# A change to a kernel

A Trainium2 kernel in raw Bass. Each change is traced through the code before it is run; then its result is given, and at the end why.

## The inputs

From the reference program:

~~~python
kernel_name = 'mk_adj_resnorm_d2_adj_512_52d435'
~~~

The reference program's inputs, by name, type and shape:

~~~text
x: float32 [128, 128, 512]
adj: int32 [128, 128, 128]
L0_gnn_W1: float32 [512, 1024]
L0_gnn_att_src1: float32 [4, 256]
L0_gnn_att_dst1: float32 [4, 256]
L0_gnn_b1: float32 [1024]
L0_gnn_W2: float32 [1024, 512]
L0_gnn_att_src2: float32 [1, 512]
L0_gnn_att_dst2: float32 [1, 512]
L0_gnn_b2: float32 [512]
L1_gnn_W: float32 [512, 512]
L1_gnn_a: float32 [1024, 1]
~~~

## The kernel

This version passes the check below. Parts that the changes do not touch are left out, as marked.

~~~python
from contextlib import ExitStack
import concourse.bass as bass
from concourse import mybir
F32 = mybir.dt.float32
F32R = mybir.dt.float32r
BF16 = mybir.dt.bfloat16
I32 = mybir.dt.int32
ALU = mybir.AluOpType
ACT = mybir.ActivationFunctionType
AX = mybir.AxisListType
P = 128
MASKED = -9e15
SLOPE = 0.2
EPS = 1e-5
def resnorm_gat_kernel(nc, x, x_t, adj_t, w1, a_src1, a_dst1, b1, w2, a_src2, a_dst2, b2, w3, a3, out):
    B, N, D = x.shape
    H, F = a_src1.shape
    HF = H * F
    assert N == P and D % P == 0 and F == 256 and D == 512
    KT1, KT2, KT3 = D // P, HF // P, D // P
    C1 = HF + 2 * H
    C1P = C1 // 3
    C2 = D + 4
# ... lines 24 to 26 left out
    LOOP_FROM, LOOP_TO, STEPS = 6, B - 4, B + 4
    with ExitStack() as ctx:
        def sb(name, shape, dt=F32):
            return ctx.enter_context(nc.sbuf_tensor(name, shape, dt))
        def sem(name):
            return ctx.enter_context(nc.semaphore(name))
        ident = sb("ident", [P, P])
        ident_b = sb("ident_b", [P, P], BF16)
        not_eye = sb("not_eye", [P, P], BF16)
        w1_hi, w1_lo = sb("w1_hi", [P, KT1, C1], F32R), sb("w1_lo", [P, KT1, C1], F32R)
        w2_hi, w2_lo = sb("w2_hi", [P, KT2, C2], F32R), sb("w2_lo", [P, KT2, C2], F32R)
        w3_hi, w3_lo = sb("w3_hi", [P, KT3, C2], F32R), sb("w3_lo", [P, KT3, C2], F32R)
        b1_rows = sb("b1_rows", [P, C1])
        b2_rows = sb("b2_rows", [P, D])
        w_raw = sb("w_raw", [P, 2, C1])
        xt = sb("xt", [P, 2, D])
        xt_hi, xt_lo = sb("xt_hi", [P, 2, D], F32R), sb("xt_lo", [P, 2, D], F32R)
        x_in, x_b2 = sb("x_in", [P, 2, D]), sb("x_b2", [P, 2, D])
        adj = sb("adj", [P, 2, N], I32)
        mask0, mask1 = sb("mask0", [P, 2, N], BF16), sb("mask1", [P, 2, N], BF16)
        mask_t = sb("mask_t", [P, N], BF16)
        att1, att2, att3 = sb("att1", [P, 2 * H]), sb("att2", [P, 2]), sb("att3", [P, 2])
        xl = sb("xl", [P, C1])
# ... lines 50 to 55 left out
        neg, ex, h = sb("neg", [P, HF]), sb("ex", [P, HF]), sb("h", [P, HF])
# ... lines 57 to 71 left out
        relu3, x1_relu3, y3 = sb("relu3", [P, D]), sb("x1_relu3", [P, D]), sb("y3", [P, D])
        res = sb("res", [P, 2, D])
        ln2, ln3 = sb("ln2", [P, 16]), sb("ln3", [P, 16])
        wide = ctx.enter_context(nc.psum_tensor("wide", [P, 3, 512], F32))
        pair = ctx.enter_context(nc.psum_tensor("pair", [P, 2, 512], F32))
        heads = ctx.enter_context(nc.psum_tensor("heads", [P, 2, 512], F32))
        score = ctx.enter_context(nc.psum_tensor("score", [P, 512], F32))
        vectors_in, bias_in = sem("vectors_in"), sem("bias_in")
        raw_in, xt_in, x_in_s, adj_in, res_out = (
            [sem(f"{n}_{c}") for c in range(2)] for n in ("raw_in", "xt_in", "x_in_s", "adj_in", "res_out"))
        ident_zero, ident_made, consts_made = sem("ident_zero"), sem("ident_made"), sem("consts_made")
        raw_pads, product_used, raw_att, w_hi_made, w_lo_made = sem("raw_pads"), sem("product_used"), sem("raw_att"), sem("w_hi_made"), sem("w_lo_made")
        (xt_hi_s, xt_lo_s, x_b2_s, mask_t_s, mask0_s, mask1_s) = map(
            sem, ("xt_hi_s", "xt_lo_s", "x_b2_s", "mask_t_s", "mask0_s", "mask1_s"))
        (xw1_s, bcast1_s, pt1_s, av1_s, ht_s) = map(sem, ("xw1_s", "bcast1_s", "pt1_s", "av1_s", "ht_s"))
        (hw2_s, bcast2_s, pt2_s, av2_s, x1t_s) = map(sem, ("hw2_s", "bcast2_s", "pt2_s", "av2_s", "x1t_s"))
        (xw3_s, bcast3_s, av3_s) = map(sem, ("xw3_s", "bcast3_s", "av3_s"))
        (att1_s, xl_s, xl_hi_s, xl_lo_s) = map(sem, ("att1_s", "xl_s", "xl_hi_s", "xl_lo_s"))
# ... lines 90 to 101 left out
                  "rden3_s", "p3_hi_s", "p3_lo_s"))
        (relu3_s, x1_relu3_s, y3_s, bn3_s, mv3_s, ve3_s, lnv3_s, guess3_s, step3_s, factor3_s, rstd3_s, res_s) = map(
            sem, ("relu3_s", "x1_relu3_s", "y3_s", "bn3_s", "mv3_s", "ve3_s", "lnv3_s", "guess3_s", "step3_s",
                  "factor3_s", "rstd3_s", "res_s"))
        def live(g):
            return not isinstance(g, int) or 0 <= g < B
        def wait(eng, s, g, per=1, short=0):
            if not isinstance(g, int) or g >= 0:
                eng.wait_ge(s, g * per + (per - short))
        def wait_dma(eng, s, g, c):
            if not isinstance(g, int) or g >= 0:
                eng.wait_ge(s[c], 8 * g + (16 - 8 * c))
        def run(eng, step):
            for i in range(LOOP_FROM):
                step(i, i % 2)
            with eng.Fori(LOOP_FROM, LOOP_TO, 2) as i:
                step(i, 0)
                step(i + 1, 1)
            for i in range(LOOP_TO, STEPS):
                step(i, i % 2)
        def weight_tiles():
            for kt in range(KT1):
                yield "w1", kt, C1, w1_hi[:, kt, :], w1_lo[:, kt, :], w1
            for kt in range(KT2):
                yield "w2", kt, C2, w2_hi[:, kt, :], w2_lo[:, kt, :], w2
            for kt in range(KT3):
                yield "w3", kt, C2, w3_hi[:, kt, :], w3_lo[:, kt, :], w3
        TILES = KT1 + KT2 + KT3
        a_src1_rows, a_dst1_rows = h, neg
        a2_rows, a3_rows = res, x1
        block = ctx.enter_context(nc.Block())
        @block.sync
        def _(sp):
            def rows(v, n):
                return v.unsqueeze(0).broadcast_to([P, n])
            sp.dma_start(a_src1_rows[:, :], rows(a_src1.rearrange("h f -> (h f)"), HF)).then_inc(vectors_in, 16)
            sp.dma_start(a_dst1_rows[:, :], rows(a_dst1.rearrange("h f -> (h f)"), HF)).then_inc(vectors_in, 16)
            sp.dma_start(a2_rows[:, 0, :], rows(a_src2.rearrange("h f -> (h f)"), D)).then_inc(vectors_in, 16)
            sp.dma_start(a2_rows[:, 1, :], rows(a_dst2.rearrange("h f -> (h f)"), D)).then_inc(vectors_in, 16)
            sp.dma_start(a3_rows[:, :, :].rearrange("p a b -> p (a b)"), rows(a3.rearrange("f o -> (f o)"), 2 * D)).then_inc(vectors_in, 16)
            for t, (_n, kt, cols, _hi, _lo, src) in enumerate(weight_tiles()):
                if t >= 2:
                    sp.wait_ge(w_hi_made, t - 1)
                    sp.wait_ge(w_lo_made, t - 1)
                n = src.shape[1]
                sp.dma_start(w_raw[:, t % 2, 0:n], src[kt * P:(kt + 1) * P, :]).then_inc(raw_in[t % 2], 16)
                if t == 1:
                    sp.dma_start(b1_rows[:, 0:HF], rows(b1, HF)).then_inc(bias_in, 16)
                    sp.dma_start(b2_rows[:, :], rows(b2, D)).then_inc(bias_in, 16)
            def load_xt(g, c):
                if live(g):
                    wait(sp, xt_hi_s, g - 2)
                    wait(sp, xt_lo_s, g - 2)
                    sp.dma_start(xt[:, c, :], x_t[g]).then_inc(xt_in[c], 16)
            def load_x(g, c):
                if live(g):
                    wait(sp, x_b2_s, g - 2)
                    sp.dma_start(x_in[:, c, :], x[g]).then_inc(x_in_s[c], 16)
            def load_adj(g, c):
                if live(g):
                    wait(sp, mask_t_s, g - 2)
                    wait(sp, mask1_s, g - 2)
                    sp.dma_start(adj[:, c, :], adj_t[g]).then_inc(adj_in[c], 16)
            def step(i, c):
                if isinstance(i, int) and i == 0:
                    for g in range(2):
                        load_xt(g, g)
                    load_adj(0, 0)
                load_x(i, c)
                load_xt(i + 2, c)
                load_adj(i + 1, 1 - c)
                g = i - 4
                if live(g):
                    wait(sp, res_s, g)
                    sp.dma_start(out[g], res[:, c, :]).then_inc(res_out[c], 16)
            run(sp, step)
            for c in range(2):
                sp.wait_ge(res_out[c], 16 * (B // 2))
        @block.tensor
        def _(pe):
            pe.wait_ge(consts_made, 1)
            def split_matmul(dst, k, kts, lhs, rhs, last=None):
                n = 0
                for a, b in ((0, 0), (0, 1), (1, 0)):
# ... lines 186 to 189 left out
                return mm
            def xw1(g, c, kts):
                if not live(g):
                    return
                if kts[0] == 0:
                    if isinstance(g, int) and g == 0:
                        pe.wait_ge(w_hi_made, KT1)
                        pe.wait_ge(w_lo_made, KT1)
                    wait(pe, xt_hi_s, g)
                    wait(pe, xt_lo_s, g)
                    wait(pe, wh_s, g - 3)
                    wait(pe, p2_lo_s, g - 2)
                for k in kts:
                    mm = split_matmul(
# ... lines 204 to 208 left out
                    mm.then_inc(xw1_s, 1)
            def hw2(g, kts):
                if not live(g):
                    return
                if kts[0] == 0:
                    if isinstance(g, int) and g == 0:
                        pe.wait_ge(w_hi_made, KT1 + KT2)
                        pe.wait_ge(w_lo_made, KT1 + KT2)
                    wait(pe, y2_s, g - 1)
                    wait(pe, z3_s, g - 2)
                    wait(pe, top3_s, g - 2)
                for k in kts:
                    if k in (0, KT2 // 2):
                        half = 1 if k == 0 else 0
# ... lines 223 to 230 left out
                    mm.then_inc(hw2_s, 1)
            def xw3(g, kts):
                if not live(g):
                    return
                if kts[0] == 0:
                    if isinstance(g, int) and g == 0:
                        pe.wait_ge(w_hi_made, TILES)
                        pe.wait_ge(w_lo_made, TILES)
                    wait(pe, x1_hi_s, g)
                    wait(pe, x1_lo_s, g)
                    if not isinstance(g, int) or g + 2 < B:
                        wait(pe, xl_s, g + 2)
                for k in kts:
                    mm = split_matmul(
# ... lines 245 to 248 left out
                if kts[-1] == KT3 - 1:
                    mm.then_inc(xw3_s, 1)
            def spread(dst, col, mask, n, done):
                for k in range(n):
                    pe.matmul(dst[:, k * N:(k + 1) * N], col[:, k:k + 1].broadcast_to([P, P]), ident[:, :],
                              is_transpose=True, start=(k == 0), stop=False, skip_group_check=True)
                pe.matmul(dst[:, 0:n * N].rearrange("p (k s) -> p k s", k=n), ident_b[:, :],
                          mask.unsqueeze(1).broadcast_to([P, n, N]), start=False, stop=True,
                          skip_group_check=True).then_inc(done, 1)
            def bcast1(g, c):
                if live(g):
# ... lines 260 to 263 left out
            def bcast2(g, c):
                if live(g):
                    wait(pe, att2_s, g)
                    wait(pe, x1_lo_s, g - 1)
                    spread(wide[:, 2, :], att2, mask0[:, c, :], 1, bcast2_s)
# ... lines 269 to 279 left out
            def pt2(g):
                if live(g):
                    wait(pe, p2_s, g)
                    pe.transpose(wide[:, 2, 0:N], p2[:, :], ident[:, :]).then_inc(pt2_s, 1)
# ... lines 284 to 310 left out
            def av_wide(dst, p_hi, p_lo, v_hi, v_lo, done):
                for n, (a, b) in enumerate(((p_hi, v_hi), (p_hi, v_lo), (p_lo, v_hi))):
                    mm = pe.matmul(dst, a[:, :], b[:, 0:D], start=(n == 0), stop=(n == 2))
                mm.then_inc(done, 1)
# ... lines 315 to 339 left out
            def step(i, c):
                xw1(i, c, [0])
                bcast3(i - 3, 1 - c)
                xw1(i, c, [1])
                ht(i - 1)
                xw1(i, c, [2, 3])
                hw2(i - 1, [0, 1])
                bcast1(i, c)
                av3(i - 3)
                hw2(i - 1, [2])
                x1t(i - 2, c)
                hw2(i - 1, [3, 4, 5, 6, 7])
                xw3(i - 2, [0])
                bcast2(i - 1, 1 - c)
                xw3(i - 2, [1])
                pt1(i)
                xw3(i - 2, [2, 3])
                pt2(i - 1)
                av1(i)
                av2(i - 1)
            run(pe, step)
        @block.scalar
        def _(act):
            act.preload_act_table_set("natural_log_exp_and_others")
            for t, (_n, kt, cols, hi, _lo, _src) in enumerate(weight_tiles()):
                act.wait_ge(raw_att, t + 1)
                act.activation(hi, w_raw[:, t % 2, 0:cols], ACT.Copy).then_inc(w_hi_made, 1)
            def wh_copy(g):
                if live(g):
                    wait(act, att3_s, g)
                    wait(act, wh_lo_s, g - 1)
                    wait(act, wh_hi_s, g - 1)
                    act.activation(wh[:, :].rearrange("p (a b) -> p a b", a=2), wide[:, 0:2, 0:C2P],
                                   ACT.Copy).then_inc(wh_s, 1)
            def wh_halves(g):
                if live(g):
                    wait(act, wh_s, g)
                    wait(act, av3_s, g - 1)
                    act.activation(wh_hi[:, :], wh[:, :], ACT.Copy).then_inc(wh_hi_s, 1)
            def exp3(g):
                if live(g):
# ... lines 381 to 387 left out
                    wait(act, av3_s, g - 1)
                    act.activation(p3_hi[:, :], p3[:, :], ACT.Copy, scale=rden3[:, 0:1]).then_inc(p3_hi_s, 1)
            def x1_halves(g):
                if live(g):
                    wait(act, x1t_s, g)
                    wait(act, xw3_s, g - 1)
                    act.activation(x1_hi[:, :], wide[:, 2, :], ACT.Copy).then_inc(x1_hi_s, 1)
            def ht_halves(g):
                if live(g):
                    for half in range(2):
                        wait(act, ht_s, g, 2, 1 - half)
                        wait(act, hw2_s, g - 1)
                        act.activation(ht_hi[:, half * 512:(half + 1) * 512], heads[:, half, :],
                                       ACT.Copy, bias=-1.0).then_inc(ht_hi_s, 1)
            def xt_halves(g, c):
                if live(g):
                    wait_dma(act, xt_in, g, c)
                    wait(act, xw1_s, g - 2)
                    act.activation(xt_hi[:, c, :], xt[:, c, :], ACT.Copy).then_inc(xt_hi_s, 1)
            def root_guess(g, ln, ve_s, lnv_s, guess_s):
                if live(g):
                    wait(act, ve_s, g)
                    act.activation(ln[:, 9:10], ln[:, 8:9], ACT.Ln).then_inc(lnv_s, 1)
                    wait(act, lnv_s, g)
                    act.activation(ln[:, 10:11], ln[:, 9:10], ACT.Exp, scale=-0.5).then_inc(guess_s, 1)
# ... lines 413 to 439 left out
            def p1_halves(g):
                if live(g):
                    wait(act, pt1_s, g)
                    wait(act, av1_s, g - 1, 2)
                    act.activation(p1_hi[:, :, :].rearrange("p a b -> p (a b)"), score[:, :],
                                   ACT.Copy).then_inc(p1_hi_s, 1)
            def x2_copy(g):
                if live(g):
# ... lines 448 to 450 left out
                    act.activation(x2[:, :].rearrange("p (a b) -> p a b", a=2), pair[:, :, 0:C2P],
                                   ACT.Copy).then_inc(x2_s, 1)
            def x2_halves(g):
                if live(g):
                    wait(act, x2_s, g)
                    wait(act, av2_s, g - 1)
                    act.activation(x2_hi[:, :], x2[:, :], ACT.Copy).then_inc(x2_hi_s, 1)
            def exp2(g):
                if live(g):
# ... lines 460 to 465 left out
            def p2_halves(g):
                if live(g):
                    wait(act, pt2_s, g)
                    wait(act, av2_s, g - 1)
                    act.activation(p2_hi[:, :], wide[:, 2, 0:N], ACT.Copy).then_inc(p2_hi_s, 1)
            def elu_negative(g, b):
                if live(g):
                    if isinstance(g, int) and g == 0 and b == 0:
                        act.wait_ge(raw_att, TILES)
                    wait(act, av1_s, g, 2, 1 - b)
                    wait(act, ex_s, g - 1, 2)
                    cols = slice(b * 512, (b + 1) * 512)
                    act.activation(neg[:, cols], heads[:, b, :], ACT.Relu, scale=-1.0).then_inc(neg_s, 1)
                    wait(act, neg_s, g, 2, 1 - b)
                    wait(act, h_s, g - 1, 2)
                    act.activation(ex[:, cols], neg[:, cols], ACT.Exp, scale=-1.0).then_inc(ex_s, 1)
            def step(i, c):
                if isinstance(i, int) and i == 0:
                    xt_halves(0, 0)
                wh_halves(i - 3)
                xt_halves(i + 1, 1 - c)
                ht_halves(i - 1)
                root_guess(i - 2, ln2, ve2_s, lnv2_s, guess2_s)
                exp3(i - 3)
                xl_halves(i)
                project1(i)
                x1_halves(i - 2)
                relu_part3(i - 3)
                exp1(i)
                x2_copy(i - 1)
                x2_halves(i - 1)
                p1_halves(i)
                exp2(i - 1)
                p2_halves(i - 1)
                wh_copy(i - 2)
                root_guess(i - 3, ln3, ve3_s, lnv3_s, guess3_s)
                elu_negative(i, 0)
                elu_negative(i, 1)
            run(act, step)
        @block.vector
        def _(dve):
            dve.wait_ge(vectors_in, 5 * 16)
            dve.memset(b1_rows[:, HF:C1], 0.0).then_inc(raw_pads, 1)
            product = 0
            for t, (name, kt, cols, _hi, _lo, _src) in enumerate(weight_tiles()):
                raw = w_raw[:, t % 2, :]
                dve.wait_ge(raw_in[t % 2], 16 * (t // 2 + 1))
                if name == "w1":
                    vecs = [(rows[:, k * F:(k + 1) * F], k * F, F)
                            for rows in (a_src1_rows, a_dst1_rows) for k in range(H)]
                    base = HF
                else:
                    rows = a2_rows if name == "w2" else a3_rows
                    vecs = [(rows[:, j, :], 0, D) for j in range(2)]
                    base = D
                if name != "w1":
                    if t >= 2:
                        dve.wait_ge(w_hi_made, t - 1)
                        dve.wait_ge(w_lo_made, t - 1)
                    dve.memset(raw[:, base + 2:base + 4], 0.0)
                for j, (vec, at, n) in enumerate(vecs):
                    if j >= HF // n:
                        dve.wait_ge(product_used, product)
                    product += 1
                    scratch = ex[:, j * n % HF:j * n % HF + n]
                    dve.tensor_tensor_reduce(scratch, raw[:, at:at + n], vec, 1.0, 0.0, ALU.mult, ALU.add,
                                             raw[:, base + j:base + j + 1]).then_inc(product_used, 1)
                dve.wait_ge(product_used, product)
                dve.sem_inc(raw_att, 1)
                dve.wait_ge(raw_att, t + 1)
            dve.wait_ge(bias_in, 2 * 16)
            def top_of(g, dst, src, bc_s, top_s):
                if live(g):
                    wait(dve, bc_s, g)
                    dve.tensor_reduce(dst, src, AX.X, ALU.max).then_inc(top_s, 1)
            def negative_top(g, top, dst_col, ntop, top_s, ntop_s):
                if live(g):
                    wait(dve, top_s, g)
                    dve.scalar_tensor_tensor(out=ntop[:, :], in0=top[:, :], scalar=-1.0, in1=dst_col,
                                             op0=ALU.mult, op1=ALU.subtract).then_inc(ntop_s, 1)
            def negative_max(g, ntop, nmax, ntop_s, nmax_s, p_s, per):
                if live(g):
                    wait(dve, ntop_s, g)
                    wait(dve, p_s, g - 1, per)
                    dve.scalar_tensor_tensor(out=nmax[:, :], in0=ntop[:, :], scalar=SLOPE, in1=ntop[:, :],
                                             op0=ALU.mult, op1=ALU.min).then_inc(nmax_s, 1)
            def project(g, z, src, dst_col, e_s, z_s):
                if live(g):
                    wait(dve, e_s, g - 1)
                    dve.tensor_scalar(z[:, :], src, dst_col, None, ALU.add).then_inc(z_s, 1)
            def leaky(g, z, e, z_s, e_s, p_s, per):
                if live(g):
                    wait(dve, z_s, g)
                    wait(dve, p_s, g - 1, per)
                    dve.scalar_tensor_tensor(out=e, in0=z, scalar=SLOPE, in1=z,
                                             op0=ALU.mult, op1=ALU.max).then_inc(e_s, 1)
            def mask_of(dst, g, c, done):
                wait_dma(dve, adj_in, g, c)
                dve.tensor_scalar(dst, adj[:, c, :], 0.0, MASKED, ALU.is_le, ALU.mult).then_inc(done, 1)
            def make_mask1(g, c):
                if live(g):
                    wait(dve, bcast3_s, g - 2)
                    mask_of(mask1[:, c, :], g, c, mask1_s)
            def make_mask_t(g, c):
                if live(g):
                    wait(dve, mask0_s, g - 1)
                    mask_of(mask_t[:, :], g, c, mask_t_s)
            def att_wh(g):
                if live(g):
                    wait(dve, xw3_s, g)
                    dve.tensor_copy(att3[:, :], wide[:, 1, S2:S2 + 2]).then_inc(att3_s, 1)
            def elu(g, b):
                if live(g):
                    wait(dve, ex_s, g, 2, 1 - b)
                    wait(dve, ht_s, g - 1, 2)
                    cols = slice(b * 512, (b + 1) * 512)
                    dve.scalar_tensor_tensor(out=h[:, cols], in0=heads[:, b, :], scalar=0.0, in1=ex[:, cols],
                                             op0=ALU.max, op1=ALU.add).then_inc(h_s, 1)
# ... lines 584 to 589 left out
            def statistics(g, ln, y, y_s, bn_s):
                if live(g):
                    wait(dve, y_s, g)
                    dve.bn_stats(ln[:, 0:6], y[:, :]).then_inc(bn_s, 1)
# ... lines 594 to 598 left out
            def add_eps(g, ln, mv_s, ve_s):
                if live(g):
                    wait(dve, mv_s, g)
                    dve.tensor_scalar(ln[:, 8:9], ln[:, 7:8], EPS, None, ALU.add).then_inc(ve_s, 1)
            def newton_step(g, ln, guess_s, step_s):
                if live(g):
                    wait(dve, guess_s, g)
                    dve.scalar_tensor_tensor(out=ln[:, 11:12], in0=ln[:, 10:11], scalar=ln[:, 10:11],
                                             in1=ln[:, 8:9], op0=ALU.mult, op1=ALU.mult).then_inc(step_s, 1)
            def newton_factor(g, ln, step_s, factor_s):
                if live(g):
                    wait(dve, step_s, g)
                    dve.tensor_scalar(ln[:, 12:13], ln[:, 11:12], -0.5, 1.5, ALU.mult,
                                      ALU.add).then_inc(factor_s, 1)
            def newton_root(g, ln, factor_s, rstd_s):
                if live(g):
                    wait(dve, factor_s, g)
                    dve.tensor_tensor(ln[:, 13:14], ln[:, 12:13], ln[:, 10:11], ALU.mult).then_inc(rstd_s, 1)
# ... lines 617 to 622 left out
            def denominator(g, den, rden, p_s, per, used_s, rden_s):
                if live(g):
                    wait(dve, p_s, g, per)
                    wait(dve, used_s, g - 1)
                    dve.reciprocal(rden[:, :], den[:, :]).then_inc(rden_s, 1)
# ... lines 628 to 633 left out
            def x1_rest(g):
                if live(g):
                    wait(dve, x1_hi_s, g)
                    wait(dve, xw3_s, g - 1)
                    dve.tensor_tensor(x1_lo[:, :], wide[:, 2, :], x1_hi[:, :], ALU.subtract).then_inc(x1_lo_s, 1)
# ... lines 639 to 646 left out
            def residual3(g):
                if live(g):
                    wait(dve, x1_relu3_s, g)
                    dve.scalar_tensor_tensor(out=y3[:, :], in0=heads[:, 0, :], scalar=SLOPE, in1=x1_relu3[:, :],
                                             op0=ALU.mult, op1=ALU.add).then_inc(y3_s, 1)
            def normalise3(g, c):
                if live(g):
                    wait(dve, rstd3_s, g)
                    wait_dma(dve, res_out, g - 2, c)
                    dve.tensor_scalar(res[:, c, :], y3[:, :], ln3[:, 6:7], ln3[:, 13:14],
                                      ALU.subtract, ALU.mult).then_inc(res_s, 1)
            def att_xl(g):
                if live(g):
# ... lines 660 to 663 left out
            def bias_xl(g):
                if live(g):
                    wait(dve, xl_hi_s, g - 1)
                    wait(dve, xl_lo_s, g - 1)
                    dve.tensor_tensor(xl[:, :].rearrange("p (a b) -> p a b", a=3), wide[:, :, 0:C1P],
                                      b1_rows[:, :].rearrange("p (a b) -> p a b", a=3),
                                      ALU.add).then_inc(xl_s, 1)
            def att_h(g):
                if live(g):
                    wait(dve, hw2_s, g)
                    dve.tensor_copy(att2[:, :], pair[:, 1, S2:S2 + 2]).then_inc(att2_s, 1)
            def p1_rest(g):
                if live(g):
                    wait(dve, p1_hi_s, g)
                    wait(dve, av1_s, g - 1, 2)
                    dve.tensor_tensor(p1_lo[:, :, :].rearrange("p a b -> p (a b)"), score[:, :],
                                      p1_hi[:, :, :].rearrange("p a b -> p (a b)"),
                                      ALU.subtract).then_inc(p1_lo_s, 1)
            def p2_rest(g):
                if live(g):
                    wait(dve, p2_hi_s, g)
                    wait(dve, av2_s, g - 1)
                    dve.tensor_tensor(p2_lo[:, :], wide[:, 2, 0:N], p2_hi[:, :], ALU.subtract).then_inc(p2_lo_s, 1)
            score_rows = score[:, :].rearrange("p (k s) -> p k s", k=H)
            def step(i, c):
                if isinstance(i, int) and i == 0:
                    make_mask_t(0, 0)
                elu(i - 1, 0)
                newton_step(i - 4, ln3, guess3_s, step3_s)
                newton_factor(i - 4, ln3, step3_s, factor3_s)
                elu(i - 1, 1)
                newton_root(i - 4, ln3, factor3_s, rstd3_s)
                residual2(i - 2, c)
                normalise3(i - 4, c)
                statistics(i - 2, ln2, y2, y2_s, bn2_s)
                top_of(i - 3, top3[:, :], pair[:, 1, 0:N], bcast3_s, top3_s)
                make_mask1(i - 1, 1 - c)
                mean_variance(i - 2, ln2, bn2_s, mv2_s)
                negative_top(i - 3, top3, att3[:, 1:2], ntop3, top3_s, ntop3_s)
                ht_rest(i - 1, [0])
                add_eps(i - 2, ln2, mv2_s, ve2_s)
                project(i - 3, z3, pair[:, 1, 0:N], att3[:, 1:2], e3_s, z3_s)
                negative_max(i - 3, ntop3, nmax3, ntop3_s, nmax3_s, p3_s, 1)
                leaky(i - 3, z3[:, :], e3[:, :], z3_s, e3_s, p3_s, 1)
                ht_rest(i - 1, [1])
                newton_step(i - 2, ln2, guess2_s, step2_s)
                att_xl(i)
                newton_factor(i - 2, ln2, step2_s, factor2_s)
                denominator(i - 3, den3, rden3, p3_s, 1, p3_lo_s, rden3_s)
                newton_root(i - 2, ln2, factor2_s, rstd2_s)
                p3_rest(i - 3)
                bias_xl(i)
                normalise2(i - 2, c)
                top_of(i, top1[:, :], score_rows, bcast1_s, top1_s)
                make_mask_t(i + 1, 1 - c)
                negative_top(i, top1, att1[:, H:2 * H], ntop1, top1_s, ntop1_s)
                negative_max(i, ntop1, nmax1, ntop1_s, nmax1_s, p1_s, H)
                leaky(i, z1[:, :, :], e1[:, :, :], z1_s, e1_s, p1_s, H)
                x1_rest(i - 2)
                denominator(i, den1, rden1, p1_s, H, p1_n_s, rden1_s)
                att_h(i - 1)
                residual3(i - 3)
                top_of(i - 1, top2[:, :], wide[:, 2, 0:N], bcast2_s, top2_s)
                project(i - 1, z2, wide[:, 2, 0:N], att2[:, 1:2], e2_s, z2_s)
                negative_top(i - 1, top2, att2[:, 1:2], ntop2, top2_s, ntop2_s)
                leaky(i - 1, z2[:, :], e2[:, :], z2_s, e2_s, p2_s, 1)
                negative_max(i - 1, ntop2, nmax2, ntop2_s, nmax2_s, p2_s, 1)
                statistics(i - 3, ln3, y3, y3_s, bn3_s)
                p1_rest(i)
                mean_variance(i - 3, ln3, bn3_s, mv3_s)
                denominator(i - 1, den2, rden2, p2_s, 1, y2_s, rden2_s)
                add_eps(i - 3, ln3, mv3_s, ve3_s)
                att_wh(i - 2)
                p2_rest(i - 1)
            run(dve, step)
        @block.gpsimd
        def _(pool):
            pool.memset(ident[:, :], 0.0).then_inc(ident_zero, 1)
            pool.wait_ge(ident_zero, 1)
            pool.affine_select(out=ident[:, :], in_=ident[:, :], compare_op=ALU.not_equal, fill=1.0, base=0,
                               pattern=[[-1, P]], channel_multiplier=1).then_inc(ident_made, 1)
            pool.wait_ge(ident_made, 1)
            pool.tensor_copy(ident_b[:, :], ident[:, :])
            pool.tensor_scalar(not_eye[:, :], ident[:, :], -1.0, 1.0, ALU.mult, ALU.add).then_inc(consts_made, 1)
            for t, (_n, kt, cols, hi, lo, _src) in enumerate(weight_tiles()):
                pool.wait_ge(w_hi_made, t + 1)
                pool.tensor_tensor(lo, w_raw[:, t % 2, 0:cols], hi, ALU.subtract).then_inc(w_lo_made, 1)
            pool.wait_ge(consts_made, 1)
            pool.wait_ge(bias_in, 2 * 16)
            def residual_bias(g, c):
                if live(g):
                    wait_dma(pool, x_in_s, g, c)
                    wait(pool, y2_s, g - 2)
                    pool.tensor_tensor(x_b2[:, c, :], x_in[:, c, :], b2_rows[:, :], ALU.add).then_inc(x_b2_s, 1)
            def residual_relu(g, c):
                if live(g):
                    wait(pool, relu3_s, g)
                    wait(pool, x1_s, g)
                    wait(pool, y3_s, g - 1)
                    pool.tensor_tensor(x1_relu3[:, :], x1[:, c, :], relu3[:, :], ALU.add).then_inc(x1_relu3_s, 1)
            def make_mask0(g, c):
                if live(g):
                    wait(pool, mask_t_s, g)
                    wait(pool, bcast2_s, g - 2)
                    pool.tensor_tensor(mask0[:, c, :], mask_t[:, :], not_eye[:, :], ALU.mult).then_inc(mask0_s, 1)
            def xl_rest(g):
                if live(g):
                    wait(pool, xl_hi_s, g)
                    wait(pool, av1_s, g - 1, 2)
                    pool.tensor_tensor(xl_lo[:, :], xl[:, 0:HF], xl_hi[:, :], ALU.subtract).then_inc(xl_lo_s, 1)
            def xt_rest(g, c):
                if live(g):
                    wait(pool, xt_hi_s, g)
                    wait(pool, xw1_s, g - 2)
                    pool.tensor_tensor(xt_lo[:, c, :], xt[:, c, :], xt_hi[:, c, :], ALU.subtract).then_inc(xt_lo_s, 1)
            def wh_rest(g):
                if live(g):
                    wait(pool, wh_hi_s, g)
                    wait(pool, av3_s, g - 1)
                    pool.tensor_tensor(wh_lo[:, :], wh[:, :], wh_hi[:, :], ALU.subtract).then_inc(wh_lo_s, 1)
            def x2_rest(g):
                if live(g):
                    wait(pool, x2_hi_s, g)
                    wait(pool, av2_s, g - 1)
                    pool.tensor_tensor(x2_lo[:, :], x2[:, :], x2_hi[:, :], ALU.subtract).then_inc(x2_lo_s, 1)
            def normalise_p1(g):
                if live(g):
                    wait(pool, rden1_s, g)
                    wait(pool, pt1_s, g - 1)
                    pool.tensor_tensor(p1_n[:, :, :], p1[:, :, :], rden1[:, :].unsqueeze(2).broadcast_to([P, H, N]),
                                       ALU.mult).then_inc(p1_n_s, 1)
            def step(i, c):
                if isinstance(i, int) and i == 0:
                    make_mask0(0, 0)
                    xt_rest(0, 0)
                wh_rest(i - 3)
                xt_rest(i + 1, 1 - c)
                residual_bias(i - 1, 1 - c)
                xl_rest(i)
                residual_relu(i - 3, 1 - c)
                normalise_p1(i)
                x2_rest(i - 1)
                make_mask0(i + 1, 1 - c)
            run(pool, step)
def kernel(x, adj, L0_gnn_W1, L0_gnn_att_src1, L0_gnn_att_dst1, L0_gnn_b1, L0_gnn_W2, L0_gnn_att_src2,
           L0_gnn_att_dst2, L0_gnn_b2, L1_gnn_W, L1_gnn_a):
    import numpy as np
    import concourse.bacc as bacc
    from concourse.bass_utils import run_bass_kernel_spmd
    x, adj = np.asarray(x), np.asarray(adj)
    B, N, D = x.shape
    given = {
        "x": x,
        "x_t": x.reshape(B, N, D // P, P).transpose(0, 3, 2, 1).reshape(B, P, D),
        "adj_t": adj.transpose(0, 2, 1),
        "w1": L0_gnn_W1, "a_src1": L0_gnn_att_src1, "a_dst1": L0_gnn_att_dst1, "b1": L0_gnn_b1,
        "w2": L0_gnn_W2, "a_src2": L0_gnn_att_src2, "a_dst2": L0_gnn_att_dst2, "b2": L0_gnn_b2,
        "w3": L1_gnn_W, "a3": L1_gnn_a,
    }
    nc = bacc.Bacc("TRN2", target_bir_lowering=False, num_devices=1)
    arrays, args = {}, {}
    for name, a in given.items():
        a = np.ascontiguousarray(a)
        arrays[f"in_{name}"] = a
        args[name] = nc.dram_tensor(f"in_{name}", a.shape, mybir.dt.from_np(a.dtype), kind="ExternalInput").ap()
    args["out"] = nc.dram_tensor("out", (B, N, D), F32, kind="ExternalOutput").ap()
    resnorm_gat_kernel(nc, **args)
    r = run_bass_kernel_spmd(nc, [arrays], core_ids=[0])
    return r.results[0]["out"]
~~~

## The check

Each version is built for the chip and then run in the instruction-level simulator with its race detector on. The run must end, and the outputs must be finite and agree with the reference within bounds. A version can fail by a data race, a semaphore race, a deadlock, NaN or inf, wrong values, a read of memory that it has not written, or a refusal by the build. The simulator fills memory that was never written with NaN and refuses most reads of bytes that still belong to an earlier tile.

## Change 1, to the kernel above

~~~diff
--- before.py
+++ after.py
@@ -38,7 +38,8 @@
         w3_hi, w3_lo = sb("w3_hi", [P, KT3, C2], F32R), sb("w3_lo", [P, KT3, C2], F32R)
         b1_rows = sb("b1_rows", [P, C1])
         b2_rows = sb("b2_rows", [P, D])
-        w_raw = sb("w_raw", [P, 2, C1])
+        w_raw = sb("w_raw", [P, 3, HF])
+        wa1, wa2, wa3 = sb("wa1", [P, KT1, 2 * H]), sb("wa2", [P, KT2, 4]), sb("wa3", [P, KT3, 4])
         xt = sb("xt", [P, 2, D])
         xt_hi, xt_lo = sb("xt_hi", [P, 2, D], F32R), sb("xt_lo", [P, 2, D], F32R)
         x_in, x_b2 = sb("x_in", [P, 2, D]), sb("x_b2", [P, 2, D])
@@ -76,11 +77,13 @@
         pair = ctx.enter_context(nc.psum_tensor("pair", [P, 2, 512], F32))
         heads = ctx.enter_context(nc.psum_tensor("heads", [P, 2, 512], F32))
         score = ctx.enter_context(nc.psum_tensor("score", [P, 512], F32))
-        vectors_in, bias_in = sem("vectors_in"), sem("bias_in")
-        raw_in, xt_in, x_in_s, adj_in, res_out = (
-            [sem(f"{n}_{c}") for c in range(2)] for n in ("raw_in", "xt_in", "x_in_s", "adj_in", "res_out"))
+        vectors1_in, vectors2_in, vectors3_in, bias_in = map(sem, ("vectors1_in", "vectors2_in", "vectors3_in", "bias_in"))
+        raw_in = [sem(f"raw_in_{u}") for u in range(KT1 + KT2 // 2 + KT3 // 2)]
+        xt_in, x_in_s, adj_in, res_out = (
+            [sem(f"{n}_{c}") for c in range(2)] for n in ("xt_in", "x_in_s", "adj_in", "res_out"))
         ident_zero, ident_made, consts_made = sem("ident_zero"), sem("ident_made"), sem("consts_made")
-        raw_pads, product_used, raw_att, w_hi_made, w_lo_made = sem("raw_pads"), sem("product_used"), sem("raw_att"), sem("w_hi_made"), sem("w_lo_made")
+        pads_made, w_hi_made, w_lo_made, product_made = map(sem, ("pads_made", "w_hi_made", "w_lo_made", "product_made"))
+        wa_hi_made, wa_lo_made = sem("wa_hi_made"), sem("wa_lo_made")
         (xt_hi_s, xt_lo_s, x_b2_s, mask_t_s, mask0_s, mask1_s) = map(
             sem, ("xt_hi_s", "xt_lo_s", "x_b2_s", "mask_t_s", "mask0_s", "mask1_s"))
         (xw1_s, bcast1_s, pt1_s, av1_s, ht_s) = map(sem, ("xw1_s", "bcast1_s", "pt1_s", "av1_s", "ht_s"))
@@ -105,6 +108,8 @@
                   "factor3_s", "rstd3_s", "res_s"))
         def live(g):
             return not isinstance(g, int) or 0 <= g < B
+        def first_step(i):
+            return isinstance(i, int) and i == 0
         def wait(eng, s, g, per=1, short=0):
             if not isinstance(g, int) or g >= 0:
                 eng.wait_ge(s, g * per + (per - short))
@@ -119,35 +124,42 @@
                 step(i + 1, 1)
             for i in range(LOOP_TO, STEPS):
                 step(i, i % 2)
-        def weight_tiles():
-            for kt in range(KT1):
-                yield "w1", kt, C1, w1_hi[:, kt, :], w1_lo[:, kt, :], w1
-            for kt in range(KT2):
-                yield "w2", kt, C2, w2_hi[:, kt, :], w2_lo[:, kt, :], w2
-            for kt in range(KT3):
-                yield "w3", kt, C2, w3_hi[:, kt, :], w3_lo[:, kt, :], w3
-        TILES = KT1 + KT2 + KT3
-        a_src1_rows, a_dst1_rows = h, neg
+        a1_rows = (h, neg)
         a2_rows, a3_rows = res, x1
+        scratch = (y3, relu3, x1_relu3)
+        vectors1 = [(r[:, k * F:(k + 1) * F], k * F, F) for r in a1_rows for k in range(H)]
+        vectors2 = [(a2_rows[:, j, :], 0, D) for j in range(2)]
+        vectors3 = [(a3_rows[:, j, :], 0, D) for j in range(2)]
+        W1, W2, W3 = ((1, HF, w1_hi, w1_lo, wa1, vectors1), (2, D, w2_hi, w2_lo, wa2, vectors2),
+                      (3, D, w3_hi, w3_lo, wa3, vectors3))
+        slots = [w_raw[:, 0], w_raw[:, 1], w_raw[:, 2], xl[:, 0:HF]] + [w_raw[:, u % 3] for u in range(6)]
+        parts = []
+        for w, src, kts, per in ((W1, w1, KT1, 1), (W2, w2, KT2, 2), (W3, w3, KT3, 2)):
+            for kt in range(0, kts, per):
+                u = len(parts)
+                done = parts[-1][6] + parts[-1][2] * len(parts[-1][0][5]) if parts else 0
+                parts.append((w, kt, per, src, slots[u].rearrange("p (t n) -> p t n", t=per),
+                              u - (4 if u < 7 else 3), done))
+        PARTS1, PARTS2, PARTS3 = range(4), range(4, 8), range(8, 10)
+        def products_through(u):
+            return parts[u][6] + parts[u][2] * len(parts[u][0][5])
+        def wait_weight(eng, us):
+            eng.wait_ge(w_hi_made, us[-1] + 1)
+            eng.wait_ge(w_lo_made, us[-1] + 1)
+            eng.wait_ge(wa_hi_made, parts[us[0]][0][0])
+            eng.wait_ge(wa_lo_made, parts[us[0]][0][0])
         block = ctx.enter_context(nc.Block())
         @block.sync
         def _(sp):
             def rows(v, n):
                 return v.unsqueeze(0).broadcast_to([P, n])
-            sp.dma_start(a_src1_rows[:, :], rows(a_src1.rearrange("h f -> (h f)"), HF)).then_inc(vectors_in, 16)
-            sp.dma_start(a_dst1_rows[:, :], rows(a_dst1.rearrange("h f -> (h f)"), HF)).then_inc(vectors_in, 16)
-            sp.dma_start(a2_rows[:, 0, :], rows(a_src2.rearrange("h f -> (h f)"), D)).then_inc(vectors_in, 16)
-            sp.dma_start(a2_rows[:, 1, :], rows(a_dst2.rearrange("h f -> (h f)"), D)).then_inc(vectors_in, 16)
-            sp.dma_start(a3_rows[:, :, :].rearrange("p a b -> p (a b)"), rows(a3.rearrange("f o -> (f o)"), 2 * D)).then_inc(vectors_in, 16)
-            for t, (_n, kt, cols, _hi, _lo, src) in enumerate(weight_tiles()):
-                if t >= 2:
-                    sp.wait_ge(w_hi_made, t - 1)
-                    sp.wait_ge(w_lo_made, t - 1)
-                n = src.shape[1]
-                sp.dma_start(w_raw[:, t % 2, 0:n], src[kt * P:(kt + 1) * P, :]).then_inc(raw_in[t % 2], 16)
-                if t == 1:
-                    sp.dma_start(b1_rows[:, 0:HF], rows(b1, HF)).then_inc(bias_in, 16)
-                    sp.dma_start(b2_rows[:, :], rows(b2, D)).then_inc(bias_in, 16)
+            def load_part(u):
+                _w, kt, n, src, raw, before, _ = parts[u]
+                if before >= 0:
+                    sp.wait_ge(w_hi_made, before + 1)
+                    sp.wait_ge(w_lo_made, before + 1)
+                    sp.wait_ge(product_made, products_through(before))
+                sp.dma_start(raw, src[kt * P:(kt + n) * P, :].rearrange("(t p) n -> p t n", p=P)).then_inc(raw_in[u], 16)
             def load_xt(g, c):
                 if live(g):
                     wait(sp, xt_hi_s, g - 2)
@@ -163,10 +175,6 @@
                     wait(sp, mask1_s, g - 2)
                     sp.dma_start(adj[:, c, :], adj_t[g]).then_inc(adj_in[c], 16)
             def step(i, c):
-                if isinstance(i, int) and i == 0:
-                    for g in range(2):
-                        load_xt(g, g)
-                    load_adj(0, 0)
                 load_x(i, c)
                 load_xt(i + 2, c)
                 load_adj(i + 1, 1 - c)
@@ -174,6 +182,22 @@
                 if live(g):
                     wait(sp, res_s, g)
                     sp.dma_start(out[g], res[:, c, :]).then_inc(res_out[c], 16)
+            load_xt(0, 0)
+            load_part(0)
+            sp.dma_start(a1_rows[0][:, :], rows(a_src1.rearrange("h f -> (h f)"), HF)).then_inc(vectors1_in, 16)
+            sp.dma_start(a1_rows[1][:, :], rows(a_dst1.rearrange("h f -> (h f)"), HF)).then_inc(vectors1_in, 16)
+            for u in PARTS1[1:]:
+                load_part(u)
+            sp.dma_start(a2_rows[:, 0, :], rows(a_src2.rearrange("h f -> (h f)"), D)).then_inc(vectors2_in, 16)
+            sp.dma_start(a2_rows[:, 1, :], rows(a_dst2.rearrange("h f -> (h f)"), D)).then_inc(vectors2_in, 16)
+            sp.dma_start(b1_rows[:, 0:HF], rows(b1, HF)).then_inc(bias_in, 16)
+            sp.dma_start(b2_rows[:, :], rows(b2, D)).then_inc(bias_in, 16)
+            load_adj(0, 0)
+            load_xt(1, 1)
+            sp.dma_start(a3_rows[:, :, :].rearrange("p a b -> p (a b)"),
+                         rows(a3.rearrange("f o -> (f o)"), 2 * D)).then_inc(vectors3_in, 16)
+            for u in (*PARTS2, *PARTS3):
+                load_part(u)
             run(sp, step)
             for c in range(2):
                 sp.wait_ge(res_out[c], 16 * (B // 2))
@@ -193,8 +217,7 @@
                     return
                 if kts[0] == 0:
                     if isinstance(g, int) and g == 0:
-                        pe.wait_ge(w_hi_made, KT1)
-                        pe.wait_ge(w_lo_made, KT1)
+                        wait_weight(pe, PARTS1)
                     wait(pe, xt_hi_s, g)
                     wait(pe, xt_lo_s, g)
                     wait(pe, wh_s, g - 3)
@@ -212,8 +235,7 @@
                     return
                 if kts[0] == 0:
                     if isinstance(g, int) and g == 0:
-                        pe.wait_ge(w_hi_made, KT1 + KT2)
-                        pe.wait_ge(w_lo_made, KT1 + KT2)
+                        wait_weight(pe, PARTS2)
                     wait(pe, y2_s, g - 1)
                     wait(pe, z3_s, g - 2)
                     wait(pe, top3_s, g - 2)
@@ -234,8 +256,7 @@
                     return
                 if kts[0] == 0:
                     if isinstance(g, int) and g == 0:
-                        pe.wait_ge(w_hi_made, TILES)
-                        pe.wait_ge(w_lo_made, TILES)
+                        wait_weight(pe, PARTS3)
                     wait(pe, x1_hi_s, g)
                     wait(pe, x1_lo_s, g)
                     if not isinstance(g, int) or g + 2 < B:
@@ -361,9 +382,16 @@
         @block.scalar
         def _(act):
             act.preload_act_table_set("natural_log_exp_and_others")
-            for t, (_n, kt, cols, hi, _lo, _src) in enumerate(weight_tiles()):
-                act.wait_ge(raw_att, t + 1)
-                act.activation(hi, w_raw[:, t % 2, 0:cols], ACT.Copy).then_inc(w_hi_made, 1)
+            def weight_hi(us):
+                for u in us:
+                    (_, cols, hi, *_), kt, n, _src, raw, _before, _done = parts[u]
+                    act.wait_ge(raw_in[u], 16)
+                    act.activation(hi[:, kt:kt + n, 0:cols], raw, ACT.Copy).then_inc(w_hi_made, 1)
+            def attention_hi(us):
+                _, cols, hi, _lo, wa, _vectors = parts[us[0]][0]
+                act.wait_ge(product_made, products_through(us[-1]))
+                act.wait_ge(pads_made, 3)
+                act.activation(hi[:, :, cols:], wa[:, :, :], ACT.Copy).then_inc(wa_hi_made, 1)
             def wh_copy(g):
                 if live(g):
                     wait(act, att3_s, g)
@@ -470,8 +498,6 @@
                     act.activation(p2_hi[:, :], wide[:, 2, 0:N], ACT.Copy).then_inc(p2_hi_s, 1)
             def elu_negative(g, b):
                 if live(g):
-                    if isinstance(g, int) and g == 0 and b == 0:
-                        act.wait_ge(raw_att, TILES)
                     wait(act, av1_s, g, 2, 1 - b)
                     wait(act, ex_s, g - 1, 2)
                     cols = slice(b * 512, (b + 1) * 512)
@@ -480,8 +506,6 @@
                     wait(act, h_s, g - 1, 2)
                     act.activation(ex[:, cols], neg[:, cols], ACT.Exp, scale=-1.0).then_inc(ex_s, 1)
             def step(i, c):
-                if isinstance(i, int) and i == 0:
-                    xt_halves(0, 0)
                 wh_halves(i - 3)
                 xt_halves(i + 1, 1 - c)
                 ht_halves(i - 1)
@@ -501,39 +525,30 @@
                 root_guess(i - 3, ln3, ve3_s, lnv3_s, guess3_s)
                 elu_negative(i, 0)
                 elu_negative(i, 1)
+                if first_step(i):
+                    attention_hi(PARTS3)
+            xt_halves(0, 0)
+            weight_hi(PARTS1)
+            attention_hi(PARTS1)
+            weight_hi(PARTS2)
+            attention_hi(PARTS2)
+            weight_hi(PARTS3)
             run(act, step)
         @block.vector
         def _(dve):
-            dve.wait_ge(vectors_in, 5 * 16)
-            dve.memset(b1_rows[:, HF:C1], 0.0).then_inc(raw_pads, 1)
-            product = 0
-            for t, (name, kt, cols, _hi, _lo, _src) in enumerate(weight_tiles()):
-                raw = w_raw[:, t % 2, :]
-                dve.wait_ge(raw_in[t % 2], 16 * (t // 2 + 1))
-                if name == "w1":
-                    vecs = [(rows[:, k * F:(k + 1) * F], k * F, F)
-                            for rows in (a_src1_rows, a_dst1_rows) for k in range(H)]
-                    base = HF
-                else:
-                    rows = a2_rows if name == "w2" else a3_rows
-                    vecs = [(rows[:, j, :], 0, D) for j in range(2)]
-                    base = D
-                if name != "w1":
-                    if t >= 2:
-                        dve.wait_ge(w_hi_made, t - 1)
-                        dve.wait_ge(w_lo_made, t - 1)
-                    dve.memset(raw[:, base + 2:base + 4], 0.0)
-                for j, (vec, at, n) in enumerate(vecs):
-                    if j >= HF // n:
-                        dve.wait_ge(product_used, product)
-                    product += 1
-                    scratch = ex[:, j * n % HF:j * n % HF + n]
-                    dve.tensor_tensor_reduce(scratch, raw[:, at:at + n], vec, 1.0, 0.0, ALU.mult, ALU.add,
-                                             raw[:, base + j:base + j + 1]).then_inc(product_used, 1)
-                dve.wait_ge(product_used, product)
-                dve.sem_inc(raw_att, 1)
-                dve.wait_ge(raw_att, t + 1)
-            dve.wait_ge(bias_in, 2 * 16)
+            def attention_columns(us, vectors_in):
+                dve.wait_ge(vectors_in, 16 if vectors_in is vectors3_in else 2 * 16)
+                for u in us:
+                    (_, _cols, _hi, _lo, wa, vectors), kt, n, _src, raw, _before, q = parts[u]
+                    dve.wait_ge(raw_in[u], 16)
+                    for t in range(n):
+                        for j, (vec, at, length) in enumerate(vectors):
+                            if q >= len(scratch):
+                                dve.wait_ge(product_made, q - len(scratch) + 1)
+                            dve.tensor_tensor_reduce(scratch[q % len(scratch)][:, 0:length],
+                                                     raw[:, t, at:at + length], vec, 1.0, 0.0, ALU.mult,
+                                                     ALU.add, wa[:, kt + t, j:j + 1]).then_inc(product_made, 1)
+                            q += 1
             def top_of(g, dst, src, bc_s, top_s):
                 if live(g):
                     wait(dve, bc_s, g)
@@ -686,8 +701,6 @@
                     dve.tensor_tensor(p2_lo[:, :], wide[:, 2, 0:N], p2_hi[:, :], ALU.subtract).then_inc(p2_lo_s, 1)
             score_rows = score[:, :].rearrange("p (k s) -> p k s", k=H)
             def step(i, c):
-                if isinstance(i, int) and i == 0:
-                    make_mask_t(0, 0)
                 elu(i - 1, 0)
                 newton_step(i - 4, ln3, guess3_s, step3_s)
                 newton_factor(i - 4, ln3, step3_s, factor3_s)
@@ -719,8 +732,12 @@
                 negative_top(i, top1, att1[:, H:2 * H], ntop1, top1_s, ntop1_s)
                 negative_max(i, ntop1, nmax1, ntop1_s, nmax1_s, p1_s, H)
                 leaky(i, z1[:, :, :], e1[:, :, :], z1_s, e1_s, p1_s, H)
+                if first_step(i):
+                    attention_columns(PARTS3[:1], vectors3_in)
                 x1_rest(i - 2)
                 denominator(i, den1, rden1, p1_s, H, p1_n_s, rden1_s)
+                if first_step(i):
+                    attention_columns(PARTS3[1:], vectors3_in)
                 att_h(i - 1)
                 residual3(i - 3)
                 top_of(i - 1, top2[:, :], wide[:, 2, 0:N], bcast2_s, top2_s)
@@ -735,6 +752,14 @@
                 add_eps(i - 3, ln3, mv3_s, ve3_s)
                 att_wh(i - 2)
                 p2_rest(i - 1)
+            dve.memset(b1_rows[:, HF:C1], 0.0).then_inc(pads_made, 1)
+            dve.memset(wa2[:, :, 2:4], 0.0).then_inc(pads_made, 1)
+            dve.memset(wa3[:, :, 2:4], 0.0).then_inc(pads_made, 1)
+            attention_columns(PARTS1, vectors1_in)
+            make_mask_t(0, 0)
+            attention_columns(PARTS2, vectors2_in)
+            dve.wait_ge(bias_in, 2 * 16)
+            dve.wait_ge(pads_made, 3)
             run(dve, step)
         @block.gpsimd
         def _(pool):
@@ -745,11 +770,16 @@
             pool.wait_ge(ident_made, 1)
             pool.tensor_copy(ident_b[:, :], ident[:, :])
             pool.tensor_scalar(not_eye[:, :], ident[:, :], -1.0, 1.0, ALU.mult, ALU.add).then_inc(consts_made, 1)
-            for t, (_n, kt, cols, hi, lo, _src) in enumerate(weight_tiles()):
-                pool.wait_ge(w_hi_made, t + 1)
-                pool.tensor_tensor(lo, w_raw[:, t % 2, 0:cols], hi, ALU.subtract).then_inc(w_lo_made, 1)
-            pool.wait_ge(consts_made, 1)
-            pool.wait_ge(bias_in, 2 * 16)
+            def weight_lo(us):
+                for u in us:
+                    (_, cols, hi, lo, *_), kt, n, _src, raw, _before, _done = parts[u]
+                    pool.wait_ge(w_hi_made, u + 1)
+                    pool.tensor_tensor(lo[:, kt:kt + n, 0:cols], raw, hi[:, kt:kt + n, 0:cols],
+                                       ALU.subtract).then_inc(w_lo_made, 1)
+            def attention_lo(us):
+                number, cols, hi, lo, wa, _vectors = parts[us[0]][0]
+                pool.wait_ge(wa_hi_made, number)
+                pool.tensor_tensor(lo[:, :, cols:], wa[:, :, :], hi[:, :, cols:], ALU.subtract).then_inc(wa_lo_made, 1)
             def residual_bias(g, c):
                 if live(g):
                     wait_dma(pool, x_in_s, g, c)
@@ -793,9 +823,6 @@
                     pool.tensor_tensor(p1_n[:, :, :], p1[:, :, :], rden1[:, :].unsqueeze(2).broadcast_to([P, H, N]),
                                        ALU.mult).then_inc(p1_n_s, 1)
             def step(i, c):
-                if isinstance(i, int) and i == 0:
-                    make_mask0(0, 0)
-                    xt_rest(0, 0)
                 wh_rest(i - 3)
                 xt_rest(i + 1, 1 - c)
                 residual_bias(i - 1, 1 - c)
@@ -804,6 +831,17 @@
                 normalise_p1(i)
                 x2_rest(i - 1)
                 make_mask0(i + 1, 1 - c)
+                if first_step(i):
+                    attention_lo(PARTS2)
+                    weight_lo(PARTS3)
+                    attention_lo(PARTS3)
+            xt_rest(0, 0)
+            weight_lo(PARTS1)
+            attention_lo(PARTS1)
+            pool.wait_ge(consts_made, 1)
+            make_mask0(0, 0)
+            weight_lo(PARTS2)
+            pool.wait_ge(bias_in, 2 * 16)
             run(pool, step)
 def kernel(x, adj, L0_gnn_W1, L0_gnn_att_src1, L0_gnn_att_dst1, L0_gnn_b1, L0_gnn_W2, L0_gnn_att_src2,
            L0_gnn_att_dst2, L0_gnn_b2, L1_gnn_W, L1_gnn_a):
~~~

### Trace

1. Hunks in order, using H=4 and HF=1024 (`heads` is two banks of 512), so KT1=4, KT2=8, KT3=4, C1=1032, C2=516.
 - Buffers: `w_raw` becomes [P,3,1024]. New `wa1` [P,4,8], `wa2` [P,8,4] and `wa3` [P,4,4].
 - Semaphores: three `vectorsN_in`, ten `raw_in`, `pads_made`, `product_made`, `wa_hi_made`, `wa_lo_made`. Removed: `vectors_in`, `raw_pads`, `product_used`, `raw_att`.
 - Tables: `parts`, `slots`, `scratch`, `wait_weight`; scratch moves from `ex` to `y3, relu3, x1_relu3`.
 - SP: `load_part`, and first loads moved ahead of `run`.
 - PE: `wait_weight` in xw1, hw2, xw3.
 - ACT: `weight_hi`, `attention_hi`; the `raw_att` wait in `elu_negative` goes.
 - DVE: `attention_columns`, three memsets, PARTS3 inside step 0.
 - Pool: `weight_lo`, `attention_lo`, the last three calls at the end of step 0.

2. Part table by hand. W1 gives u=0..3 (one k-tile, 8 products each), W2 u=4..7 and W3 u=8,9 (two k-tiles, 2 products each, so 4 per part). `done` is 0, 8, 16, 24, 32, 36, 40, 44, 48, 52, and 56 at the end. `raw_in` has 4+4+2=10 entries, one per part. Slots for u=0..9 are 0, 1, 2, xl, 0, 1, 2, 0, 1, 2. `before` is negative for u=0..3, then 0, 1, 2, 4, 5, 6. Part 4 follows part 0 in slot 0, part 7 follows part 4, part 8 follows 5 in slot 1, part 9 follows 6 in slot 2: each predecessor is the true previous holder.

3. Can a reload overwrite a slot being read? Readers are ACT (`weight_hi`), Pool (`weight_lo`) and DVE (products). `load_part` waits `w_hi_made` and `w_lo_made` at before+1 and `product_made` at `products_through(before)`. For part 7 these are 5, 5 and 36. Each count has one producing engine, working in part order. All three readers are covered.

4. Part 3 lies in `xl`. The next printed writer is `bias_xl(0)`, on `wide`, which PE fills in xw1(0) after `wait_weight(pe, PARTS1)`: w_hi 4, w_lo 4, wa_hi 1, wa_lo 1. wa_hi 1 comes after `act.wait_ge(product_made, 32)`. So all three readers of `xl` finish before the product exists. The DVE wait on `xw1_s` presumably sits in att_xl, whose lines are left out; the diff does not touch them.

5. Shapes. W1: raw [P,1,1024] into `hi[:, kt:kt+1, 0:1024]`. W2: raw [P,2,512] into `hi[:, kt:kt+2, 0:512]`. The DMA source `"(t p) n -> p t n"` gives [128,2,512], matching `slots[u].rearrange(...)`, and partitions stay in dim 0. `hi[:, :, cols:]` is [P,4,8], [P,8,4], [P,4,4], matching wa1, wa2, wa3. Pool and ACT operands are all SBUF. DVE product inputs all start at partition 0, so the differing-quadrant hazard cannot arise.

6. Who writes the wa columns? wa1: j=0..7, kt 0..3, full. wa2 and wa3: j=0,1 by products, 2:4 by memsets. `attention_hi` waits `products_through(us[-1])` (32, 48, 56) and `pads_made` 3. `attention_lo` waits `wa_hi_made` at 1, 2, 3, hence after both. Nothing is read unwritten. The pad of `b1_rows` is read by bias_xl on DVE; `dve.wait_ge(pads_made, 3)` before `run` closes that same-engine read-after-write.

7. Scratch rotation: for q≥3, `dve.wait_ge(product_made, q - len(scratch) + 1)`; q=3 waits 1 (product 0 complete), q=48 waits 46. q restarts from `done`, so PARTS3 inside step 0 continues at 48 and 52. Scratch is 512 wide against lengths 256 or 512. No two products on one buffer overlap.

8. Do later owners of the scratch collide? `relu3` is written for g=0 in step 3 by relu_part3, whose lines are left out; `y3` by residual3(0) and `x1_relu3` by residual_relu(0), in step 3. Pool's write waits `relu3_s`; attention layer 3 comes from xw3(0), gated by wa_hi 3, itself behind product 56. DVE's own write of y3 follows in its queue, waiting `x1_relu3_s`. The printed edges leave no early writer.

9. Borrowed vector rows. `neg` holds a_dst1; its writer `elu_negative(0,0)` lost the `raw_att` wait. Is it now exposed? It still waits `av1_s`, from a matmul after wa_hi 1, thus after product 32, and only W1 reads `h` and `neg`. `ex` is no longer scratch, so that half of the removed wait had nothing left to guard. `h` is written by elu(0) in DVE step 1. `res` (a2) is written in step 4. `x1` (a3) is the tighter one: its presumed writer normalise2(0), lines left out, is DVE step 2, while its readers, products 48..55, are DVE instructions of step 0. Between them DVE waits `ex_s` in elu(0): ACT's step 1 needs `attention_hi(PARTS3)` issued earlier in its FIFO, but ex_s of g=0 precedes it. Does anything else confirm completion? The Trainium skill's VectorE page says the next op does not start until the pipe empties, and warns only that a read-after-write is unsafe. Here it is a write after a read, with a whole step of DVE instructions between.

10. Vector loads: vectors1 and vectors2 have two DMAs each, waited at 32, vectors3 one at 16; each is the full total. Each `raw_in[u]` has one DMA and waits 16. `bias_in` 32.

11. Deadlock, prologue. SP: xt0, part 0, a1 vectors, parts 1..3, a2 vectors, biases, adj 0, xt1, a3, then part 4 (w_hi 1, w_lo 1, product 8). ACT: xt_halves(0), hi 0..3, attention 1 (32), hi 4..7, attention 2 (48), hi 8, 9. DVE: 32 products, make_mask_t(0,0) (adj 0 already issued), products to 48. Pool: xt_rest, lo 0..3, attention_lo 1, mask0(0), lo 4..7. Part 9 needs w_lo 7 and product 44, both reached in prologues. Part 7 needs w_lo 5, reached after mask0(0), which needs only mask_t 1. ACT therefore clears hi 9 without any engine's step 0.

12. Deadlock, step 0. DVE's part 8 and 9 products need raw_in 8 and 9, `vectors3_in` 16 and DVE's own earlier products. denominator(0) between them needs p1_s from ACT's exp1(0), ahead of attention_hi(PARTS3). Pool normalise_p1(0) needs rden1, then mask0(1) needs mask_t 2, whose adj load is in SP step 0. ACT's elu_negative(0) needs av1(0), whose p1_lo comes from DVE after part 9. Only then does attention_hi(PARTS3) need 56, already issued. Pool then runs attention_lo(PARTS2), lo 8, 9, attention_lo(PARTS3). hw2(0) in PE step 1 needs wa_lo 2, from the end of Pool step 0; PE step 0 needs none of it. There is no cycle. `first_step` is false for loop registers, so nothing repeats in the loop.

13. Space: growth is 12288−8256=4032 bytes of `w_raw` plus 320 of wa, 4352 per partition. The total cannot be formed, since declarations at lines 50 to 71 are left out. Semaphores grow by 11; lines 90 to 101 are also left out.

14. Forecast: a pass. The riskiest new access is staging part 3 in `xl`, closed by `wait_weight(pe, PARTS1)` ahead of xw1(0). The remaining doubt is the SBUF total, which the printed lines do not settle.

Verdict before the run: it passes the check (chance of passing: 88 in 100).

### Result

The version passed the check.

## Why change 1 passed

A near version deadlocked:

~~~text
DeadlockException: Deadlock detected!
simulate(): machine quiescent with 34 timeline(s) still parked — deadlock:
  core 0 I-2619: parked on SemWait { wait: SyncWait { sync_type: semaphore, id: 113, ant_name: Some("raw_in_9"), wait_mode: sem_ge_imm, wait_value: Some(16), wait_reg: None }, receive_overhead_ns: 8 }
  core 0 I-305: parked on SemWait { wait: SyncWait { sync_type: semaphore, id: 163, ant_name: Some("p1_n_s"), wait_mode: sem_ge_imm, wait_value: Some(1), wait_reg: None }, receive_overhead_ns: 29 }
[cut]
~~~

From that version to this one:

~~~diff
--- before.py
+++ after.py
@@ -833,5 +833,4 @@
                 make_mask0(i + 1, 1 - c)
                 if first_step(i):
-                    weight_lo(PARTS2[2:])
                     attention_lo(PARTS2)
                     weight_lo(PARTS3)
@@ -842,5 +841,5 @@
             pool.wait_ge(consts_made, 1)
             make_mask0(0, 0)
-            weight_lo(PARTS2[:2])
+            weight_lo(PARTS2)
             pool.wait_ge(bias_in, 2 * 16)
             run(pool, step)
~~~

The easiest place to break was ACT's prologue. `weight_hi(PARTS3)` waits `act.wait_ge(raw_in[u], 16)` for u=9 before `run(act, step)`. Part 9 has `before` = 6, so SP issues its load only after `w_lo_made` reaches 7. Pool must therefore finish the low half of part 6 without needing anything from ACT's step 0. `weight_lo(PARTS2)` ahead of `run(pool, step)` does that: it covers parts 4 to 7 and brings `w_lo_made` to 8.

The near version ran `weight_lo(PARTS2[:2])` there, parts 4 and 5, so the count stopped at 6. That admits part 8 (`before` = 5) but not part 9. `weight_lo(PARTS2[2:])` stood at the end of Pool's step 0, behind `xt_rest(i + 1, 1 - c)`. That call waits `xt_hi_s` for batch 1, made by ACT's step 0, which ACT could not enter without `raw_in_9`. The cycle is SP, ACT, Pool, SP.

The message fits: `raw_in_9` parked at 16 is likely ACT's wait, and `p1_n_s` parked at 1 is likely PE's transpose for batch 0, whose waits are left out. The deciding rule comes from the code: each queue runs in order, so an increment placed behind a wait cannot release that wait's own cause.

On a chip. No chip run of this version is shown, and a pass in the simulator leaves that open.

The trace in hindsight. The forecast was right. Step 11 decided it: "Part 9 needs w_lo 7 and product 44, both reached in prologues" recounts correctly, and "ACT therefore clears hi 9 without any engine's step 0" names what the near version lost.

Step 9 is false in saying the skill "warns only that a read-after-write is unsafe": the same page adds that a next op that is not held starts earlier. For `x1` a printed wait serves: `newton_step(0)` waits `guess2_s`, which ACT makes after `attention_hi(PARTS3)` has waited for product 56. The writer `normalise2` is left out, so that step also rested on a guess, as did step 8 on `relu_part3` and step 4 on `att_xl`. The pass settles step 13's doubts about space and semaphores.

To carry over. When prologue work on one engine is moved into or out of its first loop step, count the semaphore value each reload of a shared slot needs, and check that it is reached without anything that the engine waiting for that reload produces later in its own queue.
